# A change to a kernel

A Trainium2 kernel in raw Bass for eight cores. Each change is traced through the code before it is run; then its result is given, and at the end why.

## The inputs

From the reference program:

~~~python
kernel_name = 'mk_macaron_d2_jaxref_r8_62f761'
~~~

The reference program's inputs, by name, type and shape, before any split over the cores:

~~~text
L0_attn_x: float32 [4, 512, 128]
L0_attn_qkv_w: float32 [3072, 128]
L0_attn_out_w: float32 [128, 1024]
L0_attn_bias_p: float32 [16, 1, 1]
L0_attn_bias_a: float32 [16, 1, 1]
L0_attn_rope_freqs: float32 [32]
L0_ffn_gate_w: float32 [32, 128]
L0_ffn_gate_b: float32 [32]
L0_ffn_w1: float32 [32, 129, 512]
L0_ffn_w2: float32 [32, 513, 128]
L1_attn_Wq: float32 [128, 128]
L1_attn_Wk: float32 [128, 128]
L1_attn_Wv: float32 [128, 128]
L1_attn_Wo: float32 [128, 128]
L1_ffn_w_gate: float32 [352, 128]
L1_ffn_w_up: float32 [352, 128]
L1_ffn_w_down: float32 [128, 352]
~~~

## The kernel

This version passes the check below. Parts that the changes do not touch are left out, as marked.

~~~python
import math
from contextlib import ExitStack
import numpy as np
import concourse.bass as bass
from concourse import mybir
F32 = mybir.dt.float32
I32 = mybir.dt.int32
F32R = mybir.dt.float32r
ALU = mybir.AluOpType
ACT = mybir.ActivationFunctionType
AX = mybir.AxisListType
NCORES = 8
P = 128
B, S, D = 4, 512, 128
TB = S // P
TO = TB // 2
SO = TO * P
OWN = ((0, 3), (1, 2))
KEYS = (2 * P, 4 * P)
E, H1 = 32, 512
NJ = 4
NR = E // NJ
NC1 = H1 // P
LN_EPS = 1e-5
I4, BLK = 352, 16
I4P = 384
GR = 88
BIG = 3.0e38
WIN = S + 3 * P
NU = 8
SLOPES = [2.0 ** (-0.5 * (h + 1)) for h in range(16)]
def at(e, sem, value):
    if value <= 0:
        return
    e.wait_ge(sem, value)
class Chain:
    def __init__(self, e, sem):
        self.e, self.sem, self.n = e, sem, 0
    def __call__(self, ins):
        ins.then_inc(self.sem, 1)
        self.n += 1
        self.e.wait_ge(self.sem, self.n)
def build(nc, a, out):
    ctx = ExitStack()
    with ctx:
        def sb(name, shape, dt=F32):
            return ctx.enter_context(nc.sbuf_tensor(name, shape, dt))
        def sem(name):
            return ctx.enter_context(nc.semaphore(name))
# ... lines 50 to 71 left out
        CT = gat[:, 2, :].rearrange("p (t m) -> p t m", t=TB)
        scr = sb("scr", [P, 6, 512])
        SS = sb("SS", [P, 2, S])
        qcos = sb("qcos", [P, S])
        RB = sb("RB", [P, TB, P])
        cosT = sb("cosT", [P, S])
        sinT = sb("sinT", [P, S])
        dist = sb("dist", [P, WIN])
        Dm = sb("Dm", [P, KEYS[0] + KEYS[1]])
        parity = sb("parity", [P, 2])
# ... lines 82 to 95 left out
        PS = ctx.enter_context(nc.psum_tensor("PS", [P, 8, 512], F32))
        phase1, phase2 = ExitStack(), ExitStack()
        def own(stack, name, shape, dt=F32):
            return stack.enter_context(nc.sbuf_tensor(name, shape, dt))
# ... lines 100 to 114 left out
        PT0_odd = own(phase2, "PT0_odd", [P, 2, 4, S])
        QS0, KH0, KL0 = (QS0_even, QS0_odd), (KH0_even, KH0_odd), (KL0_even, KL0_odd)
        EARLY_V = 4
        def V0(n):
            v = W1[:, 16 * WIN + n * S:16 * WIN + (n + 1) * S] if n < EARLY_V else gat[:, 0, :]
            return v.rearrange("p (k m) -> p k m", k=4)
        LOW = (low_bits[:, 0, :], low_bits[:, 1, :])
        COSP = (qcos[:, :], kcs[:, 0, :])
        SINP = (gat[:, 3, :], kcs[:, 1, :])
        HIGH = (scr[:, 5, :], gat[:, 1, :])
        OT = gat[:, 2, :]
        PP = scr[:, 0:4, :]
        RS = scr[:, 4, :]
# ... lines 128 to 176 left out
        def end_stage(e):
            e.drain().then_inc(s_bar, 1)
        def wait_stage(e, k):
            at(e, s_bar, 5 * k)
        def barrier(e, k):
            end_stage(e)
            wait_stage(e, k)
        XN_BEFORE = (0, 4, 8, 12, 16, 20)
        def ln_dve(e, ch, l, src, tiles):
            ln_stats(e, ch, l, src, tiles)
            ln_apply(e, src, range(tiles))
        def ln_stats(e, ch, l, src, tiles):
            for t in range(tiles):
                last = e.bn_stats(st[:, t, :], src[:, t, :])
            last.then_inc(s_st, 1)
            e.wait_ge(s_st, l + 1)
            for t in range(tiles):
                last = e.bn_aggr(mv[:, t, :], st[:, t, :])
            last.then_inc(s_ln, 1)
            e.wait_ge(s_std, l + 1)
            ch(e.reciprocal(rstd[:, 0:tiles], std[:, 0:tiles]))
        def ln_apply(e, src, tiles):
            for t in tiles:
                e.tensor_scalar(xn[:, t, :], src[:, t, :], mv[:, t, 0:1], rstd[:, t:t + 1], ALU.subtract, ALU.mult).then_inc(s_xn, 1)
        def ln_table(e, l):
            e.activation(warm[:, l:l + 1], eps[:, 0:1], ACT.Sqrt)
        def ln_act(e, l, tiles):
            e.wait_ge(s_ln, l + 1)
            e.activation(std[:, 0:tiles], mv[:, 0:tiles, 1], ACT.Sqrt, bias=eps[:, 0:1]).then_inc(s_std, 1)
            e.activation(warm[:, 6 + l:7 + l], eps[:, 0:1], ACT.Silu if l in (3, 5) else ACT.Exp)
            wait_stage(e, l)
        def keep_warm(e, bank, count):
            for _ in range(count):
                e.matmul(PS[:, bank, 0:P], ident[:, :], ident[:, :], start=True, stop=True)
        def xt_pe(e, l, k):
            for t in range(TB):
                e.wait_ge(s_xn, XN_BEFORE[l] + t + 1)
                last = e.transpose(PS[:, 0, t * P:(t + 1) * P], xn[:, t, :], ident[:, :])
            last.then_inc(s_tp, 1)
        def xt_act(e, k):
            e.wait_ge(s_tp, k + 1)
            e.activation(xT[:, :], PS[:, 0, :], ACT.Copy).then_inc(s_xT, 1)
        WARM_LN, WARM_COPY, WARM_TOP8, WARM_QUANT, WARM_H, WARM_STEP = 8, 4, 14, (22, 14), (28, 10), 3
        def moe_pe(e, r, k):
            if r == 1:
                keep_warm(e, 2, WARM_LN)
            xt_pe(e, 2 * r, k)
            if r == 0:
                e.wait_ge(s_gw, 1)
            else:
                keep_warm(e, 2, WARM_COPY)
            e.wait_ge(s_xT, k + 1)
            e.matmul(PS[:, 4, :], gwTp[:, :], xT[:, :], start=True, stop=True).then_inc(s_lg, 1)
            if r == 0:
                e.wait_ge(s_ldb, 16)
                e.wait_ge(s_sl1, 1)
            e.matmul(PS[:, 1, :], sel1[:, :], b1p, start=True, stop=False, skip_group_check=True)
            e.matmul(PS[:, 3, 0:D], sel1[:, :], b2p, start=True, stop=False, skip_group_check=True)
            if r == 1:
                keep_warm(e, 2, WARM_TOP8)
            e.wait_ge(s_C, r + 1)
            for t in range(TB):
                last = e.transpose(PS[:, 5, t * P:(t + 1) * P], prob[:, t * P:(t + 1) * P], ident[:, :])
            last.then_inc(s_ctp, 1)
            keep_warm(e, 2, WARM_COPY)
            e.wait_ge(s_CT, r + 1)
            for t in range(TB):
                last = e.matmul(PS[:, 6, 0:P], xn[:, t, :], CT[:, t, :], start=(t == 0), stop=(t == TB - 1))
            last.then_inc(s_mps, 1)
            e.wait_ge(s_mT, r + 1)
            for g in range(NR):
                e.wait_ge(s_w1[g], 16 * (r + 1))
                for j in range(NJ):
                    last = e.matmul(PS[32 * j:32 * j + NR, 1, :], mTm[:, j, NR * g:NR * g + NR], w1_sb[:, NJ * g + j, :],
                                    start=False, stop=(g == NR - 1), skip_group_check=True)
            last.then_inc(s_h, 1)
            e.wait_ge(s_hg, r + 1)
            for c in range(NC1):
                last = e.transpose(PS[:, 2, c * P:(c + 1) * P], hsb[:, c::NC1], ident[:, :])
            last.then_inc(s_htp, 1)
            e.wait_ge(s_hT, r + 1)
            for g in range(NR):
                if r == 0 and g >= NR // 2:
                    keep_warm(e, 7, WARM_COPY)
                e.wait_ge(s_w2[g], 16 * (r + 1))
                for c in range(NC1):
                    for j in range(NJ):
                        last = e.matmul(PS[32 * j:32 * j + NR, 3, 0:D], hTm[:, c, j, NR * g:NR * g + NR],
                                        w2_sb[:, NJ * g + j, c, :], start=False, stop=(g == NR - 1 and c == NC1 - 1),
                                        skip_group_check=True)
            last.then_inc(s_ops, 1)
            e.wait_ge(s_o, r + 1)
            for t in range(TB):
                last = e.matmul(PS[:, 7, t * P:(t + 1) * P], prob[:, t * P:(t + 1) * P], o_sb[:, :], start=True, stop=True,
                                skip_group_check=True)
            last.then_inc(s_y0, 1)
            if r == 1:
                prep_pe(e)
        def moe_act(e, r, k):
# ... lines 276 to 279 left out
            e.wait_ge(s_ctp, r + 1)
            e.activation(gat[:, 2, :], PS[:, 5, :], ACT.Copy).then_inc(s_CT, 1)
            if r == 0:
                prep_act(e)
            e.wait_ge(s_h, r + 1)
            e.activation(hsb, PS[:, 1, :], ACT.Gelu).then_inc(s_hg, 1)
            if r == 0:
                e.wait_ge(s_pc, 1)
                e.wait_ge(s_abs, 1)
                for h in range(16):
                    e.activation(T0[:, h, :], dist[:, :], ACT.Ln, bias=1.0, scale=acol[:, h:h + 1]).then_inc(s_log, 1)
            e.wait_ge(s_ops, r + 1)
            e.activation(o_sb[:, :], PS[:, 3, 0:D], ACT.Copy).then_inc(s_o, 1)
            ln_table(e, 2 * r + 1)
            if r == 1:
                prep_copies(e)
        s_pc, s_abs = sem("attn0_bias_scales_ready"), sem("distances_ready")
        def table(e, h):
            e.wait_ge(s_log, h + 1)
            e.tensor_scalar(T0[:, h, :], T0[:, h, :], pcol[:, h:h + 1], None, ALU.mult).then_inc(s_tab, 1)
        def moe_dve(e, ch, r):
            ln_dve(e, ch, 2 * r, x, TB)
# ... lines 302 to 313 left out
            ch(e.max(top[:, :], prob))
            e.tensor_scalar(col[:, 0:1], top[:, 0:1], -1.0, None, ALU.mult).then_inc(s_nm, 1)
            e.match_replace(rest, top[:, :], prob, BIG)
            e.wait_ge(s_ex, r + 1)
# ... lines 318 to 349 left out
        MAGIC = 1.5 * 2.0 ** 22
        def quant_scale(e, ch, src, sc, ri):
            ch(e.tensor_reduce(sc, src, AX.X, ALU.max, apply_absolute_value=True))
            ch(e.tensor_scalar(sc, sc, 1.0 / 6.0, 1e-12, ALU.mult, ALU.max))
            ch(e.reciprocal(ri, sc))
        def quant_magic(e, ch, src, ri, xs, ex, m):
            ch(e.scalar_tensor_tensor(xs, src, 1.0 - 2.0 ** -22, ri, ALU.mult, ALU.mult))
            ch(e.tensor_scalar(ex, xs.bitcast(I32), 0x7F800000, None, ALU.bitwise_and))
            return e.tensor_scalar(m, ex.bitcast(F32), 1.0, MAGIC, ALU.max, ALU.mult)
        def bc(sc, nb):
            return sc.unsqueeze(2).broadcast_to([sc.shape[0], nb, BLK])
        def blocks(v):
            return v.rearrange("p (n k) -> p n k", k=BLK)
        def weight_operands(rows, nb):
            n = nb * BLK
            return q8_sc[0:rows, 0:nb], q8_ri[0:rows, 0:nb], q8_xs[0:rows, 0:n], q8_e[0:rows, 0:n], q8_m[0:rows, 0:n]
        def weight_scale(e, ch, w, rows, nb):
            sc, ri, xs, ex, m = weight_operands(rows, nb)
            quant_scale(e, ch, blocks(w), sc, ri)
            ch(quant_magic(e, ch, blocks(w), bc(ri, nb), blocks(xs), blocks(ex.bitcast(I32)), blocks(m)))
        def weight_round(e, ch, w, rows, nb):
            sc, ri, xs, ex, m = weight_operands(rows, nb)
            ch(e.tensor_tensor(xs, xs, m, ALU.add))
            ch(e.tensor_tensor(xs, xs, m, ALU.subtract))
            e.tensor_tensor(blocks(w), blocks(xs), bc(sc, nb), ALU.mult).then_inc(s_wq, 1)
        def gate_up(half):
            return wraw[0:GR, 4 * half:4 * half + 4, :].rearrange("p j d -> p (j d)"), GR, 4 * D // BLK
        def down_weight():
            return wdraw, P, I4 // BLK
# ... lines 379 to 384 left out
        UT = (TB // 2, TO // 2)
        def q_operands(r, kind, p):
            nt = UT[r]
            if kind == "x":
                src = dst = blocks(xn[:, nt * p:nt * p + nt, :].rearrange("p t d -> p (t d)"))
                n = nt * D
            else:
                src = blocks(f_h[:, p, 0:nt, :].rearrange("p t i -> p (t i)"))
                dst = f_hq[:, p, 0:nt, 0:I4].rearrange("p t (n k) -> p t n k", k=BLK)
                n = nt * I4
            return src, dst, [v[:, p, 0:n] for v in (q_xs, q_e, q_m)], [v[:, p, 0:n // BLK] for v in (q_sc, q_ri)]
        def quant_round(e, ch, r, kind, p):
# ... lines 397 to 400 left out
            if kind == "x":
                return e.tensor_tensor(dst, blocks(xs), bc(sc, nb), ALU.mult).then_inc(s_qx, 1)
            nt = UT[r]
            xb = blocks(xs).rearrange("p (t n) k -> p t n k", t=nt)
# ... lines 405 to 408 left out
        def banks(r, p, first):
            return slice(first, first + 2) if UT[r] == 2 else slice(first + p, first + p + 1)
        def h_tile(r, p, k):
            return TB * r + UT[r] * p + k
        def h_parts(r, p, k):
            return r + 1 if p == 0 else UT[0] * r + k + 1
# ... lines 415 to 455 left out
        def fp4_act(e, r, l):
            nt = UT[r]
            ln_act(e, l, 2 * nt)
            for p in range(2):
                n = 2 * r + p
                e.wait_ge(s_fxt, n + 1)
                e.activation(xT[:, nt * p * P:nt * (p + 1) * P], PS[:, 0, 0:nt * P], ACT.Copy).then_inc(s_fxT, 1)
                e.wait_ge(s_ga, n + 1)
                e.activation(f_sg[:, p, 0:nt, :], PS[:, banks(r, p, 2), 0:I4], ACT.Silu).then_inc(s_sg, 1)
# ... lines 465 to 471 left out
        def fp4_dve(e, ch, r, l, src_x):
            nt = UT[r]
            def scale(kind, p):
                src, dst, (xs, ex, mm), (sc, ri) = q_operands(r, kind, p)
                quant_scale(e, ch, src, sc, ri)
                return quant_magic(e, ch, src, bc(ri, sc.shape[-1]), blocks(xs), blocks(ex.bitcast(I32)), blocks(mm))
# ... lines 478 to 486 left out
            for p in range(2):
# ... lines 488 to 492 left out
                if p == 0:
                    scale("h", p).then_inc(s_q1, 1)
                else:
                    ch(scale("h", p))
# ... lines 497 to 505 left out
        def fp4_pool(e, ch, r):
            e.wait_ge(s_q1, r + 1)
            quant_round(e, ch, r, "h", 0)
        BOTH = ("scores_in_psum", "scores_ready", "exp_ready", "recip_ready", "recip_spread", "probsT_in_psum",
                "probsT_ready", "rsum_in_psum", "rsum_ready", "v_ready", "out_in_psum", "outT_ready", "y_in_psum")
        ONLY = (("q_in_psum", "k_in_psum", "v_in_psum", "q_rotated", "k_rotated", "q_ready", "k_ready", "q_high", "k_high",
                 "q_low", "k_low", "q_stacked", "k_stacked", "first_q0_masked", "first_q1_masked"),
                ("q_in_psum", "k_in_psum", "v_in_psum", "all_v_ready", "q_high", "k_high", "q_low", "k_low", "q_masked",
                 "probsT_ready_dve"))
        QK = ("q", "k")
        STACKED = (4 * 16, 8 * 16)
        names = {(w, n): sem(f"a{w}_{n}") for w in (0, 1) for n in BOTH + ONLY[w]}
        def g_(w, n):
            return names[(w, n)]
        HB = (2, 4)
        NB = (8, 4)
        QT = (TB, TO)
        def width(w, u):
            return S if w == 0 else KEYS[u % TO]
        def v_bank(n):
            return (2, 3, 6, 7)[n] if n < EARLY_V else 4
        PV_AT, RSUMS_AT, RSUMS_COPY_AT, OUT_AT, Y_AT = (3, 3, 6, 6), 5, 6, 0, 2
        T_LAG, EVAC_LAG = 1, 2
        PT = ((PT0_even, PT0_odd), (PT1[:, 0], PT1[:, 1]))
        LAST = tuple((((0, n // 2, 6), (n // 2, n, 4))) for n in (S, SO))
        RBW = (RB, RB1)
        DVE_EVAC = ((), (1, 5))
        def qk1_bank(n, k):
            if k == 0:
                half = (0, 0, SO, SO)[n]
                return PS[:, (5, 6, 6, 5)[n], half:half + SO]
            return PS[:, (4, 2, 4, 7)[n], :]
        def score_bank(w, U):
            return U % 2 if w == 0 or U < NU else (0, 1, 4)[U % 3]
        def wait_evac(e, w, U):
            if U < 0:
                return
            n, u = divmod(U, NU)
            late = DVE_EVAC[w]
            if u in late:
                e.wait_ge(g_(w, "probsT_ready_dve"), n * len(late) + late.index(u) + 1)
            else:
                e.wait_ge(g_(w, "probsT_ready"), n * (NU - len(late)) + sum(v not in late for v in range(u + 1)))
        def evac(e, w, n, u):
            e.wait_ge(g_(w, "probsT_in_psum"), n * NU + u + 1)
            at(e, g_(w, "out_in_psum"), n - 1)
            h, qt = u // QT[w], u % QT[w]
            nk = width(w, u) // P
            dst = PT[w][n % 2][:, h, 0:nk, qt * P:(qt + 1) * P]
            src = PS[:, 2 + u % 2, 0:nk * P].rearrange("p (k m) -> p k m", k=nk)
            if u in DVE_EVAC[w]:
                e.tensor_copy(dst, src).then_inc(g_(w, "probsT_ready_dve"), 1)
            else:
                e.activation(dst, src, ACT.Copy).then_inc(g_(w, "probsT_ready"), 1)
        def wait_stacked(e, k, n):
            at(e, g_(0, QK[k] + "_stacked"), n * STACKED[k])
        K_FIRST = PT0_odd[:, 0, 0, :]
        def q_first(h):
            return PT0_odd[:, 0, 1 + h, :]
        def att_pe(e, w):
            def scores(n, u):
                U = n * NU + u
                bank = score_bank(w, U)
                if w == 1 and U == NU:
                    e.wait_ge(g_(1, "k_low"), 3)
                else:
                    at(e, g_(w, "scores_ready"), U - 1 if w == 0 or U < NU else U - 2)
                h, qt = u // QT[w], u % QT[w]
                q0 = qt * P
                if w == 0 and n == 0:
                    if u == 0:
                        e.wait_ge(g_(0, "k_ready"), 1)
                    if qt == 0:
                        e.wait_ge(g_(0, ("first_q0_masked", "first_q1_masked")[h]), 1)
                    last = e.matmul(PS[:, bank, :], q_first(h)[:, q0:q0 + P], K_FIRST, start=True, stop=True)
                elif w == 0:
                    if u == 0:
                        for k in range(2):
                            wait_stacked(e, k, n)
                    lhs = QS0[n % 2][:, h, q0:q0 + P]
                    e.matmul(PS[:, bank, :], lhs, KH0[n % 2][:, h, :], start=True, stop=False)
                    last = e.matmul(PS[:, bank, :], lhs, KL0[n % 2][:, h, :], start=False, stop=True)
                else:
                    if n == 0 or u == 0:
                        e.wait_ge(g_(1, "q_masked"), h + 1 if n == 0 else 4 + n)
                    wd_ = width(1, u)
                    last = e.matmul(PS[:, bank, 0:wd_], QP1[:, n, h, q0:q0 + P], K4[:, n, 0:wd_], start=True, stop=True)
                last.then_inc(g_(w, "scores_in_psum"), 1)
            def proj(n, k):
                if k == 0:
                    at(e, g_(0, "v_ready"), n - 2)
                else:
                    at(e, g_(0, "rsum_ready"), n - 3)
                at(e, g_(0, QK[k] + "_rotated"), n)
                e.matmul(PS[:, 4 + k, :], wqkv[:, n, k, :], xT[:, :], start=True, stop=True).then_inc(g_(0, QK[k] + "_in_psum"), 1)
            def v_proj(n):
                if n >= EARLY_V:
                    e.wait_ge(g_(0, "q_rotated"), min(n + 3, NB[0]))
                for t in range(TB):
                    last = e.matmul(PS[:, v_bank(n), t * P:(t + 1) * P], xT[:, t * P:(t + 1) * P], wqkv[:, n, 2, :], start=True, stop=True,
                                    skip_group_check=True)
                last.then_inc(g_(0, "v_in_psum"), 1)
            def proj1(n, k):
                if (n, k) in ((2, 1), (3, 0)):
                    e.wait_ge(g_(1, QK[k] + "_low"), 1)
                rhs = (xTo, xT)[k]
                e.matmul(qk1_bank(n, k), wqk1[:, k, n, :], rhs[:, :], start=True, stop=True)\
                    .then_inc(g_(1, QK[k] + "_in_psum"), 1)
            def probs_t(n, u):
                U = n * NU + u
                wait_evac(e, w, U - 2)
                if w == 1 and n == 0:
                    keep_warm(e, 2 + u % 2, WARM_STEP)
                e.wait_ge(g_(w, "exp_ready"), U + 1)
                for k in range(width(w, u) // P):
                    last = e.transpose(PS[:, 2 + u % 2, k * P:(k + 1) * P], PP[:, u % 4, k * P:(k + 1) * P], ident[:, :])
                last.then_inc(g_(w, "probsT_in_psum"), 1)
            def pv(n, k):
                if k == 0:
                    wait_evac(e, w, (n + 1) * NU - 1)
                    if DVE_EVAC[w]:
                        wait_evac(e, w, n * NU + DVE_EVAC[w][-1])
                    e.wait_ge(g_(w, "v_ready"), n + 1)
                    at(e, g_(w, "outT_ready"), n)
                    if (w, n) == (1, 0):
                        e.wait_ge(g_(1, "q_low"), 3)
                M = P // HB[w]
                q0, q1 = (0, S) if w == 0 else (0 if k * P < KEYS[0] else P, SO)
                for h in range(HB[w]):
# ... lines 635 to 639 left out
            def rsums(n):
                e.wait_ge(g_(w, "recip_spread"), n + 1)
                at(e, g_(w, "rsum_ready"), n)
                if w == 0:
                    e.wait_ge(g_(0, "k_rotated"), min(n + 4, NB[0]))
                else:
                    e.wait_ge(g_(1, "q_low"), 4)
                for t in range(QT[w]):
                    last = e.transpose(PS[:, 5, t * P:(t + 1) * P], RBW[w][:, t, :], ident[:, :])
                last.then_inc(g_(w, "rsum_in_psum"), 1)
            def y(n):
                e.wait_ge(g_(w, "outT_ready"), n + 1)
                if (w, n) == (1, 0):
                    e.wait_ge(g_(1, "k_low"), 4)
                y_tiles(n, range(QT[w]))
            def y_tiles(n, tiles):
                rhs = wo1[:, n, :] if w == 1 else wo0[:, n, :]
                for t in tiles:
                    last = e.matmul(PS[:, 7, t * P:(t + 1) * P], OT[:, t * P:(t + 1) * P], rhs,
                                    start=(n == 0 and t == 0), stop=(n == NB[w] - 1), skip_group_check=True)
                last.then_inc(g_(w, "y_in_psum"), 1)
            N = NB[w]
            if w == 0:
                keep_warm(e, 7, 10)
                xt_pe(e, 1, 1)
                keep_warm(e, 7, WARM_COPY)
                e.wait_ge(s_ldq, 16)
                e.wait_ge(s_xT, 2)
                proj(0, 1)
                proj(0, 0)
                v_proj(0)
                v_proj(1)
                proj(1, 1)
                v_proj(2)
                v_proj(3)
                proj(1, 0)
            else:
                keep_warm(e, 7, WARM_LN)
                xt_pe(e, 4, 3)
                keep_warm(e, 7, WARM_COPY)
                e.wait_ge(s_ld1, 16 * 6)
# ... lines 681 to 690 left out
                last.then_inc(g_(1, "v_in_psum"), 1)
                proj1(3, 1)
            scores(0, 0)
            scores(0, 1)
            done = 2
            if w == 0:
                e.wait_ge(g_(0, "v_ready"), EARLY_V)
                e.wait_ge(s_ldo, 16)
            else:
                proj1(2, 1)
                proj1(3, 0)
                e.wait_ge(g_(1, "k_low"), 2)
                e.wait_ge(g_(1, "all_v_ready"), 1)
            for n in range(N):
                for u in range(NU):
                    ahead = n * NU + u + (3 if w == 1 and n * NU + u >= NU - 2 else 2)
                    while done <= min(ahead, N * NU - 1):
                        scores(done // NU, done % NU)
                        done += 1
                    if w == 0:
                        if u in (0, 2) and n + 2 < N:
                            proj(n + 2, 1 if u == 0 else 0)
                        if u == 7 and n >= EARLY_V:
                            v_proj(n)
                    for k in range(4):
                        if n >= 1 and u == PV_AT[k]:
                            pv(n - 1, k)
                    if n >= 1 and u == RSUMS_AT:
                        rsums(n - 1)
# ... lines 720 to 728 left out
            for i, (q0, q1, bank) in enumerate(LAST[w]):
                for u in (max(v for v in range(NU) if v % QT[w] < q1 // P), *DVE_EVAC[w]):
                    wait_evac(e, w, (N - 1) * NU + u)
                e.wait_ge(g_(w, "v_ready"), N)
                e.wait_ge(g_(w, "outT_ready"), N - 1)
                M = P // HB[w]
# ... lines 735 to 746 left out
        SCALED = (2, 3)
        def scaled_buffer(w):
            return lambda U: (SS, SS1)[w][:, U % SCALED[w], :]
        def att_act(e, w):
            N = NB[w]
            scaled = scaled_buffer(w)
            def exps(n, u):
                U = n * NU + u
                e.wait_ge(g_(w, "scores_ready"), U + 1)
                at(e, g_(w, "probsT_in_psum"), U - 3)
                wd_ = width(w, u)
                e.activation(PP[:, u % 4, 0:wd_], scaled(U)[:, 0:wd_], ACT.Exp, bias=nmax[:, u % 4:u % 4 + 1],
                             scale=-1.0, accum_out=sums[:, u % 4:u % 4 + 1]).then_inc(g_(w, "exp_ready"), 1)
            def rsums(n):
                e.wait_ge(g_(w, "rsum_in_psum"), n + 1)
                at(e, g_(w, "outT_ready"), n)
                e.activation(RS[:, 0:QT[w] * P], PS[:, 5, 0:QT[w] * P], ACT.Copy).then_inc(g_(w, "rsum_ready"), 1)
            def v_copy(n):
                if n > EARLY_V:
                    e.wait_ge(g_(0, "out_in_psum"), n)
                e.wait_ge(g_(0, "v_in_psum"), n + 1)
                e.activation(V0(n).rearrange("p k m -> p (k m)"), PS[:, v_bank(n), :], ACT.Copy).then_inc(g_(0, "v_ready"), 1)
            def high(n, k):
                e.wait_ge(g_(0, QK[k] + "_ready"), n + 1)
                wait_stacked(e, k, n - 1)
                if k == 1:
                    at(e, g_(0, "scores_in_psum"), (n - 1) * NU)
                e.activation(HIGH[k].bitcast(F32R), COSP[k], ACT.Copy).then_inc(g_(0, QK[k] + "_high"), 1)
            def high1(n, k):
                e.wait_ge(g_(1, QK[k] + "_in_psum"), (1, 3, 3, 4)[n] if k == 0 else (1, 2, 4, 4)[n])
                if k == 0:
                    if n == 2:
                        e.wait_ge(g_(1, "q_low"), 2)
                    e.activation(Q4[:, n, :].bitcast(F32R), qk1_bank(n, 0), ACT.Copy, scale=qscale[:, n:n + 1])\
                        .then_inc(g_(1, "q_high"), 1)
                else:
                    e.activation(K4[:, n, :], qk1_bank(n, 1), ACT.Copy).then_inc(g_(1, "k_high"), 1)
            if w == 0:
                xt_act(e, 1)
                v_copy(0)
                v_copy(1)
                e.wait_ge(g_(0, "q_ready"), 1)
                e.activation(q_first(1), COSP[0], ACT.Copy, scale=parity[:, 1:2]).then_inc(g_(0, "first_q1_masked"), 1)
                v_copy(2)
                v_copy(3)
                high(1, 1)
            else:
                xt_act(e, 3)
                for n, k in ((0, 1), (0, 0), (1, 1)):
                    high1(n, k)
                e.wait_ge(g_(1, "v_in_psum"), 1)
                e.activation(V1[:, :, :].rearrange("p t m -> p (t m)"), PS[:, 3, :], ACT.Copy).then_inc(g_(1, "all_v_ready"), 1)
                high1(1, 0)
            for n in range(N):
                for u in range(NU):
# ... lines 802 to 806 left out
                        high1(2 + u // 4, (u - 1) % 3)
                    if u == RSUMS_COPY_AT and n >= 1:
                        rsums(n - 1)
                    if w == 0:
                        if u == 0 and n > EARLY_V:
                            v_copy(n - 1)
                        for m, k in {0: {2: ((1, 0),), 5: ((2, 1),)}, 1: {0: ((2, 0),), 5: ((3, 1),), 7: ((3, 0),)}}\
                                .get(n, {5: ((n + 2, 1),), 7: ((n + 2, 0),)}).get(u, ()):
                            if m < N:
                                high(m, k)
            for u in range(NU - EVAC_LAG, NU):
                evac(e, w, N - 1, u)
                if w == 0 and u == NU - 2:
                    v_copy(N - 1)
            rsums(N - 1)
        def add(e, n, k):
            e.wait_ge(g_(0, QK[k] + "_rotated"), n + 1)
            e.tensor_tensor(K_FIRST if (n, k) == (0, 1) else COSP[k], COSP[k], SINP[k], ALU.add).then_inc(g_(0, QK[k] + "_ready"), 1)
        def low(e, n, k):
            e.wait_ge(g_(0, QK[k] + "_high"), n)
            wait_stacked(e, k, n - 1)
            e.tensor_tensor(LOW[k], COSP[k], HIGH[k], ALU.subtract).then_inc(g_(0, QK[k] + "_low"), 1)
        def att_dve(e, ch, w):
            N = NB[w]
            ns = SCALED[w]
            scaled = scaled_buffer(w)
            def recip(n, u):
                e.reciprocal(rsum[:, n % 2, u:u + 1], sums[:, u % 4:u % 4 + 1]).then_inc(g_(w, "recip_ready"), 1)
            def step(n, u):
                U = n * NU + u
                e.wait_ge(g_(w, "scores_in_psum"), U + 1)
                if U >= ns:
                    e.wait_ge(g_(w, "exp_ready"), U - ns + 1)
                    recip((U - ns) // NU, (U - ns) % NU)
                wd_ = width(w, u)
                if w == 0:
                    h, qt = u // TB, u % TB
                    u0 = 3 * P - P * qt
                    e.wait_ge(s_tab, 2 * n + h + 1)
                    bias, scale = T0[:, 2 * n + h, u0:u0 + wd_], -0.125
                else:
                    h, o = u // TO, u % TO
                    c0 = KEYS[0] * o
                    bias, scale = Dm[:, c0:c0 + wd_], -SLOPES[4 * n + h]
                e.tensor_tensor_reduce(scaled(U)[:, 0:wd_], PS[:, score_bank(w, U), 0:wd_], bias, scale=scale, scalar=BIG, op0=ALU.add,
                                       op1=ALU.min, accum_out=nmax[:, u % 4:u % 4 + 1]).then_inc(g_(w, "scores_ready"), 1)
            def out_t(n):
                e.wait_ge(g_(w, "out_in_psum"), n + 1)
                e.wait_ge(g_(w, "rsum_ready"), n + 1)
                at(e, g_(w, "y_in_psum"), n)
                wd_ = QT[w] * P
                e.tensor_tensor(OT[:, 0:wd_], PS[:, 6, 0:wd_], RS[:, 0:wd_], ALU.mult).then_inc(g_(w, "outT_ready"), 1)
            def rope(n, k, part):
                if part == 0:
                    e.wait_ge(g_(0, QK[k] + "_in_psum"), n + 1)
                    if (n, k) == (1, 0):
                        e.wait_ge(g_(0, "first_q1_masked"), 1)
                    at(e, g_(0, QK[k] + "_low"), n - 1)
                    e.tensor_tensor(COSP[k], PS[:, 4 + k, :], cosT[:, :], ALU.mult)
                elif part == 1:
                    e.tensor_tensor(SINP[k][0:64, :], PS[64:128, 4 + k, :], sinT[64:128, :], ALU.mult)
                else:
                    e.tensor_tensor(SINP[k][64:128, :], PS[0:64, 4 + k, :], sinT[0:64, :], ALU.mult)\
                        .then_inc(g_(0, QK[k] + "_rotated"), 1)
            def low1(n, k):
                e.wait_ge(g_(1, QK[k] + "_high"), n + 1)
                if k == 1:
                    e.tensor_tensor(K4[64:128, n, :], qk1_bank(n, 1)[64:128, :], K4[64:128, n, :].bitcast(F32), ALU.subtract)\
                        .then_inc(g_(1, "k_low"), 1)
                else:
                    for r0 in (32, 96):
                        last = e.scalar_tensor_tensor(Q4[r0:r0 + 32, n, :], qk1_bank(n, 0)[r0:r0 + 32, :], qscale[r0:r0 + 32, n:n + 1],
                                                      Q4[r0:r0 + 32, n, :], ALU.mult, ALU.subtract)
                    last.then_inc(g_(1, "q_low"), 1)
            def mask_first():
                e.wait_ge(g_(1, "q_low"), 1)
                for h in range(4):
                    e.tensor_scalar(QP1[:, 0, h, :], Q4[:, 0, :], hmask4[:, h:h + 1], None, ALU.mult).then_inc(g_(1, "q_masked"), 1)
            if w == 0:
                ln_dve(e, ch, 1, x, TB)
                wait_stage(e, 1)
                for k in (1, 0):
                    for part in range(3):
                        rope(0, k, part)
                    add(e, 0, k)
                e.wait_ge(g_(0, "q_ready"), 1)
                e.tensor_scalar(q_first(0), COSP[0], parity[:, 0:1], None, ALU.mult).then_inc(g_(0, "first_q0_masked"), 1)
                for part in range(3):
                    rope(1, 1, part)
                add(e, 1, 1)
            else:
                ln_dve(e, ch, 4, x, TB)
                wait_stage(e, 4)
                e.wait_ge(s_xT, 4)
                xt3, xo3 = xT[:, :].rearrange("p (t m) -> p t m", t=TB), xTo[:, :].rearrange("p (t m) -> p t m", t=TO)
                ch(e.tensor_scalar(xo3, xt3[:, 1:3, :], mine[:, 1:2], None, ALU.mult))
                e.scalar_tensor_tensor(xo3, xt3[:, 0::3, :], mine[:, 0:1], xo3, ALU.mult, ALU.add).then_inc(s_xTo, 1)
                low1(0, 1)
                low1(0, 0)
                mask_first()
            for n in range(N):
                for u in range(NU):
                    step(n, u)
                    if w == 0:
                        if n == 0 and u < 2:
                            for part in ((0,), (1, 2))[u]:
                                rope(1, 0, part)
                        k_at = 3 if n == 0 else 2
                        for k, part in {k_at: ((1, 0), (1, 1), (1, 2)), 4: ((0, 0), (0, 1)), 5: ((0, 2),)}.get(u, ()):
                            if n + 2 < N:
                                rope(n + 2, k, part)
                    if w == 1:
                        split = {0: (1, 1), 1: (1, 0), 2: (2, 0), 3: (2, 1), 5: (3, 0), 6: (3, 1)}
# ... lines 920 to 929 left out
            for u in range(NU - ns, NU):
                e.wait_ge(g_(w, "exp_ready"), (N - 1) * NU + u + 1)
                recip(N - 1, u)
            out_t(N - 2)
# ... lines 934 to 945 left out
        def att_pool(e, ch, w):
            N = NB[w]
            def spread(n):
                e.wait_ge(g_(w, "recip_ready"), (n + 1) * NU)
                at(e, g_(w, "rsum_in_psum"), n)
                shape = [P, QT[w], HB[w], P // HB[w]]
                e.tensor_tensor(RBW[w][:, :, :].rearrange("p t (h m) -> p t h m", h=HB[w]),
                                rsum[:, n % 2, 0:NU].rearrange("p (h t) -> p t h", t=QT[w]).unsqueeze(3).broadcast_to(shape),
                                one[:, 0:1].unsqueeze(2).unsqueeze(3).broadcast_to(shape), ALU.mult).then_inc(g_(w, "recip_spread"), 1)
            def masks(n):
                e.wait_ge(g_(1, "q_low"), n + 1)
                shape = [P, 4, SO]
                e.tensor_tensor(QP1[:, n, :, :], Q4[:, n, :].unsqueeze(1).broadcast_to(shape),
                                hmask4[:, :].unsqueeze(2).broadcast_to(shape), ALU.mult).then_inc(g_(1, "q_masked"), 1)
            if w == 0:
                low(e, 1, 1)
                add(e, 1, 0)
                low(e, 1, 0)
            else:
                ch(e.memset(VS1[:, :, :, :, :], 0.0))
                e.wait_ge(g_(1, "all_v_ready"), 1)
                for n in range(N):
                    e.tensor_copy(VS1[:, n, :, :, 0:8],
                                  V1[:, :, 32 * n:32 * n + 32].rearrange("p k (j d) -> p k j d", j=4)).then_inc(g_(1, "v_ready"), 1)
                    if n == 0:
                        masks(1)
# ... lines 972 to 981 left out
            spread(N - 1)
        def stacks(e, n, k, part):
            src = (HIGH[k], LOW[k])[part]
            e.wait_ge(g_(0, QK[k] + ("_high", "_low")[part]), n)
            for h in range(2):
                if k == 0:
                    p0 = 64 * part
                    e.dma_start(QS0[n % 2][p0:p0 + 64, h, :].bitcast(F32), src[h::2, :]).then_inc(g_(0, "q_stacked"), 16)
                else:
                    dst = (KH0, KL0)[part][n % 2]
                    for c in (0, 64):
                        e.dma_start(dst[c:c + 64, h, :].bitcast(F32), src[h::2, :]).then_inc(g_(0, "k_stacked"), 16)
        def att0_sp(e):
            done = 0
            for n in range(1, NB[0]):
# ... lines 997 to 1000 left out
                while done < NR - 2 and (done + 1) * NJ * H1 <= heads * WIN:
                    e.wait_ge(g_(0, "scores_ready"), heads * TB)
                    w1_load(e, done)
                    done += 1
            e.wait_ge(g_(0, "out_in_psum"), EARLY_V)
            w1_load(e, NR - 1)
            for g in range(done, NR - 3):
                e.wait_ge(g_(0, "scores_ready"), -(-(g + 1) * NJ * H1 // WIN) * TB)
                w1_load(e, g)
            e.wait_ge(g_(0, "q_ready"), NB[0])
            e.dma_start(wdraw, a["wdn"]).then_inc(s_ldd, 16)
            for k in range(2):
# ... lines 1013 to 1032 left out
        def fp4_load(e, half):
            e.dma_start(wraw[0:GR, 4 * half:4 * half + 4, :], a["wgu"][half].rearrange("(j p) d -> p j d", p=GR)).then_inc(s_ldg[half], 16)
        def w1_load(e, g):
            n = NJ * H1
            e.dma_start(W1[:, n * g:n * (g + 1)], a["w1"][g]).then_inc(s_w1[g], 16)
        def w2_load(e, g):
            n = NJ * NC1 * D
            e.dma_start(W2[:, n * g:n * (g + 1)], a["w2"][g]).then_inc(s_w2[g], 16)
        def consts_pool(e, ch):
# ... lines 1042 to 1048 left out
            e.tensor_copy(sel1[:, :].rearrange("p (j b) -> p j b", j=NJ)[:, :, 0:NR],
                          ident[0:E, 0:E].rearrange("p (r j) -> p j r", j=NJ)).then_inc(s_sl1, 1)
            e.iota(cosT[:, :], [[1, S]], base=0, channel_multiplier=0, allow_small_or_imprecise_dtypes=True).then_inc(s_io, 1)
            ch(e.iota(dist[:, :], [[1, WIN]], base=-3 * P, channel_multiplier=-1, allow_small_or_imprecise_dtypes=True))
            for c in range(2):
# ... lines 1054 to 1061 left out
        TWO_PI = 2.0 * math.pi
# ... lines 1063 to 1065 left out
        RND = 1.5 * 2.0 ** 23
# ... lines 1067 to 1089 left out
            def window(start, w):
                cut = WIN // 2
                if start < cut < start + w:
                    return [(0, cut - start, d1[:, 0, start:cut]), (cut - start, w, d1[:, 1, 0:start + w - cut])]
                c = start // cut
                return [(0, w, d1[:, c, start - c * cut:start - c * cut + w])]
# ... lines 1096 to 1105 left out
        def prep_copies(e):
            for i, (bank, dst) in enumerate(((6, wd[:, :, :].rearrange("p c m -> p (c m)")), (2, wgu[:, I4:]), (1, wgu[:, 0:I4]))):
                e.wait_ge(s_wtp, i + 1)
                e.activation(dst, PS[:, bank, 0:dst.shape[-1]], ACT.Copy).then_inc(s_wcp, 1)
        def prep_act(e):
            e.wait_ge(s_d1, 2)
            e.activation(dist[:, :], dist[:, :], ACT.Abs).then_inc(s_abs, 1)
            e.wait_ge(s_trig, 1)
            e.activation(cosT[:, :], scr[:, 0, :], ACT.Sin).then_inc(s_trg, 1)
            e.activation(sinT[:, :], scr[:, 2, :], ACT.Sin).then_inc(s_trg, 1)
        def prep_pe(e):
            e.wait_ge(s_wq, 1)
            for c in range(3):
                last = e.transpose(PS[:, 6, c * P:(c + 1) * P], wdraw_p[:, c * P:(c + 1) * P], ident[:, :])
            last.then_inc(s_wtp, 1)
            for half, bank in ((1, 2), (0, 1)):
                e.wait_ge(s_wq, 3 - half)
                for j in range(4):
                    last = e.transpose(PS[:, bank, j * GR:(j + 1) * GR], wraw[0:GR, 4 * half + j, :], ident[0:GR, 0:GR])
                last.then_inc(s_wtp, 1)
# ... lines 1126 to 1217 left out
def kernel(**inputs):
# ... lines 1219 to 1227 left out
    wqk1 = _np.stack([_np.tile(t[w].reshape(D, 4, 1, 32), (1, 1, 4, 1)).reshape(D, 4, P) for w in ("L1_attn_Wq", "L1_attn_Wk")])
# ... lines 1229 to 1241 left out
    cst = _np.concatenate([
        t["L0_ffn_gate_w"].T, _np.zeros((P, 2), _np.float32),
        _np.tile(t["L0_attn_bias_a"].reshape(1, 16), (P, 1)), _np.tile(t["L0_attn_bias_p"].reshape(1, 16), (P, 1)),
        qscale, _np.tile(_np.repeat(t["L0_attn_rope_freqs"], 2), 2).reshape(P, 1), gate_b.reshape(P, 1)], axis=1)
# ... lines 1246 to 1252 left out
    aps = {k[3:]: nc.dram_tensor(k, v.shape, _mybir.dt.from_np(v.dtype), kind="ExternalInput").ap() for k, v in maps[0].items()}
    out = nc.dram_tensor("out", (TO, P, D), F32, kind="ExternalOutput").ap()
# ... lines 1255 to 1262 left out
~~~

## The check

Each version is built for the chip and then run in the instruction-level simulator with its race detector on. The run must end, and the outputs must be finite and agree with the reference within bounds. A version can fail by a data race, a semaphore race, a deadlock, NaN or inf, wrong values, a read of memory that it has not written, or a refusal by the build. The simulator fills memory that was never written with NaN and refuses most reads of bytes that still belong to an earlier tile.

## Change 1, to the kernel above

~~~diff
--- before.py
+++ after.py
@@ -216,7 +216,7 @@
         def xt_act(e, k):
             e.wait_ge(s_tp, k + 1)
             e.activation(xT[:, :], PS[:, 0, :], ACT.Copy).then_inc(s_xT, 1)
-        WARM_LN, WARM_COPY, WARM_TOP8, WARM_QUANT, WARM_H, WARM_STEP = 8, 4, 14, (22, 14), (28, 10), 3
+        WARM_LN, WARM_COPY, WARM_TOP8, WARM_QUANT, WARM_H = 8, 4, 14, (22, 14), (18, 10)
         def moe_pe(e, r, k):
             if r == 1:
                 keep_warm(e, 2, WARM_LN)
@@ -509,7 +509,8 @@
         BOTH = ("scores_in_psum", "scores_ready", "exp_ready", "recip_ready", "recip_spread", "probsT_in_psum",
                 "probsT_ready", "rsum_in_psum", "rsum_ready", "v_ready", "out_in_psum", "outT_ready", "y_in_psum")
         ONLY = (("q_in_psum", "k_in_psum", "v_in_psum", "q_rotated", "k_rotated", "q_ready", "k_ready", "q_high", "k_high",
-                 "q_low", "k_low", "q_stacked", "k_stacked", "first_q0_masked", "first_q1_masked"),
+                 "q_low", "k_low", "q_stacked", "k_stacked", "first_q0_masked", "first_q1_masked", "q_cos", "k_cos",
+                 "q_swapped", "k_swapped"),
                 ("q_in_psum", "k_in_psum", "v_in_psum", "all_v_ready", "q_high", "k_high", "q_low", "k_low", "q_masked",
                  "probsT_ready_dve"))
         QK = ("q", "k")
@@ -562,6 +563,10 @@
         K_FIRST = PT0_odd[:, 0, 0, :]
         def q_first(h):
             return PT0_odd[:, 0, 1 + h, :]
+        def cos_part(n, k):
+            return PT0_odd[:, 1, 2 - 2 * k, :] if n == 0 else COSP[k]
+        def sin_part(n, k):
+            return PT0_odd[:, 1, 3 - 2 * k, :] if n == 0 else SINP[k]
         def att_pe(e, w):
             def scores(n, u):
                 U = n * NU + u
@@ -596,7 +601,11 @@
                     at(e, g_(0, "v_ready"), n - 2)
                 else:
                     at(e, g_(0, "rsum_ready"), n - 3)
-                at(e, g_(0, QK[k] + "_rotated"), n)
+                if (n, k) == (1, 1):
+                    e.wait_ge(g_(0, "k_cos"), 1)
+                    e.wait_ge(g_(0, "k_swapped"), 1)
+                else:
+                    at(e, g_(0, QK[k] + "_rotated"), n)
                 e.matmul(PS[:, 4 + k, :], wqkv[:, n, k, :], xT[:, :], start=True, stop=True).then_inc(g_(0, QK[k] + "_in_psum"), 1)
             def v_proj(n):
                 if n >= EARLY_V:
@@ -613,10 +622,8 @@
                     .then_inc(g_(1, QK[k] + "_in_psum"), 1)
             def probs_t(n, u):
                 U = n * NU + u
+                e.wait_ge(g_(w, "exp_ready"), U + 1)
                 wait_evac(e, w, U - 2)
-                if w == 1 and n == 0:
-                    keep_warm(e, 2 + u % 2, WARM_STEP)
-                e.wait_ge(g_(w, "exp_ready"), U + 1)
                 for k in range(width(w, u) // P):
                     last = e.transpose(PS[:, 2 + u % 2, k * P:(k + 1) * P], PP[:, u % 4, k * P:(k + 1) * P], ident[:, :])
                 last.then_inc(g_(w, "probsT_in_psum"), 1)
@@ -625,7 +632,7 @@
                     wait_evac(e, w, (n + 1) * NU - 1)
                     if DVE_EVAC[w]:
                         wait_evac(e, w, n * NU + DVE_EVAC[w][-1])
-                    e.wait_ge(g_(w, "v_ready"), n + 1)
+                    e.wait_ge(g_(w, "v_ready"), max(n + 1, EARLY_V) if w == 0 else n + 1)
                     at(e, g_(w, "outT_ready"), n)
                     if (w, n) == (1, 0):
                         e.wait_ge(g_(1, "q_low"), 3)
@@ -668,10 +675,8 @@
                 proj(0, 1)
                 proj(0, 0)
                 v_proj(0)
+                proj(1, 1)
                 v_proj(1)
-                proj(1, 1)
-                v_proj(2)
-                v_proj(3)
                 proj(1, 0)
             else:
                 keep_warm(e, 7, WARM_LN)
@@ -694,7 +699,7 @@
             scores(0, 1)
             done = 2
             if w == 0:
-                e.wait_ge(g_(0, "v_ready"), EARLY_V)
+                e.wait_ge(g_(0, "v_ready"), 2)
                 e.wait_ge(s_ldo, 16)
             else:
                 proj1(2, 1)
@@ -710,6 +715,8 @@
                     if w == 0:
                         if u in (0, 2) and n + 2 < N:
                             proj(n + 2, 1 if u == 0 else 0)
+                        if n == 0 and u in (1, 3):
+                            v_proj(2 + u // 2)
                         if u == 7 and n >= EARLY_V:
                             v_proj(n)
                     for k in range(4):
@@ -766,6 +773,10 @@
                     e.wait_ge(g_(0, "out_in_psum"), n)
                 e.wait_ge(g_(0, "v_in_psum"), n + 1)
                 e.activation(V0(n).rearrange("p k m -> p (k m)"), PS[:, v_bank(n), :], ACT.Copy).then_inc(g_(0, "v_ready"), 1)
+            def swap(n, k):
+                e.wait_ge(g_(0, QK[k] + "_in_psum"), n + 1)
+                e.activation(sin_part(n, k)[0:64, :], PS[64:128, 4 + k, :], ACT.Copy)
+                e.activation(sin_part(n, k)[64:128, :], PS[0:64, 4 + k, :], ACT.Copy).then_inc(g_(0, QK[k] + "_swapped"), 1)
             def high(n, k):
                 e.wait_ge(g_(0, QK[k] + "_ready"), n + 1)
                 wait_stacked(e, k, n - 1)
@@ -783,13 +794,13 @@
                     e.activation(K4[:, n, :], qk1_bank(n, 1), ACT.Copy).then_inc(g_(1, "k_high"), 1)
             if w == 0:
                 xt_act(e, 1)
+                swap(0, 1)
                 v_copy(0)
+                swap(1, 1)
+                e.wait_ge(g_(0, "q_ready"), 1)
+                e.activation(q_first(1), cos_part(0, 0), ACT.Copy, scale=parity[:, 1:2]).then_inc(g_(0, "first_q1_masked"), 1)
                 v_copy(1)
-                e.wait_ge(g_(0, "q_ready"), 1)
-                e.activation(q_first(1), COSP[0], ACT.Copy, scale=parity[:, 1:2]).then_inc(g_(0, "first_q1_masked"), 1)
-                v_copy(2)
-                v_copy(3)
-                high(1, 1)
+                swap(1, 0)
             else:
                 xt_act(e, 3)
                 for n, k in ((0, 1), (0, 0), (1, 1)):
@@ -810,7 +821,9 @@
                     if w == 0:
                         if u == 0 and n > EARLY_V:
                             v_copy(n - 1)
-                        for m, k in {0: {2: ((1, 0),), 5: ((2, 1),)}, 1: {0: ((2, 0),), 5: ((3, 1),), 7: ((3, 0),)}}\
+                        if n == 0 and u in (2, 4):
+                            v_copy(1 + u // 2)
+                        for m, k in {0: {0: ((1, 1),), 2: ((1, 0),), 5: ((2, 1),)}, 1: {0: ((2, 0),), 5: ((3, 1),), 7: ((3, 0),)}}\
                                 .get(n, {5: ((n + 2, 1),), 7: ((n + 2, 0),)}).get(u, ()):
                             if m < N:
                                 high(m, k)
@@ -819,9 +832,15 @@
                 if w == 0 and u == NU - 2:
                     v_copy(N - 1)
             rsums(N - 1)
+        SWAPPED = ((0, 1), (1, 1), (1, 0))
         def add(e, n, k):
             e.wait_ge(g_(0, QK[k] + "_rotated"), n + 1)
-            e.tensor_tensor(K_FIRST if (n, k) == (0, 1) else COSP[k], COSP[k], SINP[k], ALU.add).then_inc(g_(0, QK[k] + "_ready"), 1)
+            e.tensor_tensor(K_FIRST if (n, k) == (0, 1) else cos_part(n, k), cos_part(n, k), sin_part(n, k),
+                            ALU.subtract if (n, k) in SWAPPED else ALU.add).then_inc(g_(0, QK[k] + "_ready"), 1)
+        def sin_pool(e, n, k):
+            e.wait_ge(g_(0, QK[k] + "_swapped"), 1 if k == 0 else n + 1)
+            e.wait_ge(g_(0, QK[k] + "_cos"), 1 if k == 0 else n + 1)
+            e.tensor_tensor(sin_part(n, k), sin_part(n, k), sinT[:, :], ALU.mult).then_inc(g_(0, QK[k] + "_rotated"), 1)
         def low(e, n, k):
             e.wait_ge(g_(0, QK[k] + "_high"), n)
             wait_stacked(e, k, n - 1)
@@ -859,15 +878,16 @@
             def rope(n, k, part):
                 if part == 0:
                     e.wait_ge(g_(0, QK[k] + "_in_psum"), n + 1)
-                    if (n, k) == (1, 0):
-                        e.wait_ge(g_(0, "first_q1_masked"), 1)
                     at(e, g_(0, QK[k] + "_low"), n - 1)
-                    e.tensor_tensor(COSP[k], PS[:, 4 + k, :], cosT[:, :], ALU.mult)
+                    e.tensor_tensor(cos_part(n, k), PS[:, 4 + k, :], cosT[:, :], ALU.mult)
                 elif part == 1:
-                    e.tensor_tensor(SINP[k][0:64, :], PS[64:128, 4 + k, :], sinT[64:128, :], ALU.mult)
+                    e.tensor_tensor(sin_part(n, k)[0:64, :], PS[64:128, 4 + k, :], sinT[64:128, :], ALU.mult)
                 else:
-                    e.tensor_tensor(SINP[k][64:128, :], PS[0:64, 4 + k, :], sinT[0:64, :], ALU.mult)\
+                    e.tensor_tensor(sin_part(n, k)[64:128, :], PS[0:64, 4 + k, :], sinT[0:64, :], ALU.mult)\
                         .then_inc(g_(0, QK[k] + "_rotated"), 1)
+            def cos_only(n, k):
+                e.wait_ge(g_(0, QK[k] + "_in_psum"), n + 1)
+                e.tensor_tensor(cos_part(n, k), PS[:, 4 + k, :], cosT[:, :], ALU.mult).then_inc(g_(0, QK[k] + "_cos"), 1)
             def low1(n, k):
                 e.wait_ge(g_(1, QK[k] + "_high"), n + 1)
                 if k == 1:
@@ -885,15 +905,14 @@
             if w == 0:
                 ln_dve(e, ch, 1, x, TB)
                 wait_stage(e, 1)
-                for k in (1, 0):
-                    for part in range(3):
-                        rope(0, k, part)
-                    add(e, 0, k)
+                cos_only(0, 1)
+                for part in range(3):
+                    rope(0, 0, part)
+                add(e, 0, 0)
                 e.wait_ge(g_(0, "q_ready"), 1)
-                e.tensor_scalar(q_first(0), COSP[0], parity[:, 0:1], None, ALU.mult).then_inc(g_(0, "first_q0_masked"), 1)
-                for part in range(3):
-                    rope(1, 1, part)
-                add(e, 1, 1)
+                e.tensor_scalar(q_first(0), cos_part(0, 0), parity[:, 0:1], None, ALU.mult).then_inc(g_(0, "first_q0_masked"), 1)
+                cos_only(1, 1)
+                cos_only(1, 0)
             else:
                 ln_dve(e, ch, 4, x, TB)
                 wait_stage(e, 4)
@@ -908,9 +927,8 @@
                 for u in range(NU):
                     step(n, u)
                     if w == 0:
-                        if n == 0 and u < 2:
-                            for part in ((0,), (1, 2))[u]:
-                                rope(1, 0, part)
+                        if n == 0 and u == 0:
+                            add(e, 1, 1)
                         k_at = 3 if n == 0 else 2
                         for k, part in {k_at: ((1, 0), (1, 1), (1, 2)), 4: ((0, 0), (0, 1)), 5: ((0, 2),)}.get(u, ()):
                             if n + 2 < N:
@@ -958,8 +976,12 @@
                 e.tensor_tensor(QP1[:, n, :, :], Q4[:, n, :].unsqueeze(1).broadcast_to(shape),
                                 hmask4[:, :].unsqueeze(2).broadcast_to(shape), ALU.mult).then_inc(g_(1, "q_masked"), 1)
             if w == 0:
+                sin_pool(e, 0, 1)
+                add(e, 0, 1)
+                sin_pool(e, 1, 1)
+                sin_pool(e, 1, 0)
+                add(e, 1, 0)
                 low(e, 1, 1)
-                add(e, 1, 0)
                 low(e, 1, 0)
             else:
                 ch(e.memset(VS1[:, :, :, :, :], 0.0))
~~~

### Trace

1. The diff, hunk by hunk.
- Constants: `WARM_STEP` goes, and `WARM_H` becomes (18, 10).
- Names: semaphores `q_cos`, `k_cos`, `q_swapped`, `k_swapped` are added.
- `cos_part`/`sin_part`: for n=0 they are slices [1, 0..3] of `PT0_odd`; otherwise `COSP`/`SINP`.
- `proj(1,1)`: waits on `k_cos` and `k_swapped` instead of `k_rotated`.
- `probs_t`: the two waits swap and the warm matmuls go.
- `pv`: w=0 waits for `v_ready` of at least 4.
- PE prologue: `v_proj(2)` and `v_proj(3)` (banks 6, 7) move into the loop at n=0, u=1 and 3.
- ACT: `swap` copies PSUM bank 4+k to `sin_part` with halves exchanged; `v_copy(2)`, `v_copy(3)` and `high(1,1)` move into the loop.
- Pool: `sin_pool` multiplies by `sinT`; `add(0,1)` moves here.
- DVE: `cos_only` replaces `rope` for (0,1), (1,1) and (1,0); `add(1,1)` moves to u=0.

2. Is the arithmetic kept? The old rows 0:64 were `PS[64:128] * sinT[64:128]`, then added. The new rows are `PS[64:128] * sinT[0:64]`, then subtracted. They agree if the two halves of `sinT` are negatives of each other. A rotary table with its sign folded in has that form, and `add` subtracts exactly for the three `SWAPPED` pairs; (0,0) still uses `rope` and adds. The table's lines are left out, so the sign is consistent but not confirmed by printed code.

3. Semaphore counts.
- `k_cos` and `k_swapped` reach 2, from (0,1) and (1,1). `q_cos` and `q_swapped` reach 1, from (1,0); `sin_pool` waits for 1 when k=0 and n+1 when k=1, which matches.
- `k_rotated`: Pool gives 1 and 2. `rope(2,1)` on DVE gives 3 only after `proj(2,1)`, which waits for 2.
- `q_rotated`: DVE gives 1, and `proj(1,0)` waits for it; `sin_pool(1,0)` then gives 2.
- `k_ready`: Pool's `add(0,1)` gives 1. `add(1,1)` follows `step(0,0)`, which needs `scores(0,0)`, which waited for `k_ready` 1. The increments on two engines are ordered.

4. Can the prologue deadlock? PE runs proj(0,1), proj(0,0), v_proj(0), then proj(1,1). That last one needs `cos_only(0,1)` and `swap(0,1)`, the first w=0 attention work on each queue after normalisation and the xT copy. ACT then does v_copy(0) and swap(1,1), and waits for `q_ready`, supplied by DVE before `cos_only(1,1)`. `proj(1,0)` needs `q_rotated` 1, from `rope(0,0)`. Pool's chain needs `k_cos` 2 and `k_swapped` 2; both arrive without scores. `add(1,1)` then finds `k_rotated` 2. No cycle appears.

5. Moved V projections. At u=1, `2 + u // 2` is 2; at u=3 it is 3. ACT's `1 + u // 2` at u=2 and 4 gives 2 and 3. PE issues each without waiting for its copy. Banks 6 and 7 are next needed by `pv` from n=1 and by `y` from n=2, and `max(n + 1, EARLY_V)` requires all four copies first. Banks 2 and 3 are free for `probs_t` after `wait_ge(v_ready, 2)`. Parts of these loops are left out, but the printed waits close the bank reuse.

6. Buffers. `cos_part(0,·)` and `sin_part(0,·)` occupy `PT0_odd[:,1,0..3]`, disjoint from `K_FIRST` and `q_first` in [:,0,0..2]. The first n=1 evacuation follows n=0 scores, which follow `k_ready` and the masks, so these reads are done. The removed `first_q1_masked` wait protected `COSP[0]`; its reader now uses `PT0_odd`, so that hazard is gone. `rope(2,k)` still waits for `low` 1, reached after `add(1,k)` and `high(1,k)`. Pool operands are SBUF only, which is legal.

7. PSUM reuse against PE. `proj(1,1)` overwrites bank 5 only after `k_cos` 1 and `k_swapped` 1; `proj(2,k)` waits for rotated 2, and `sin_pool` waited for both readers. Matmul against reader is closed.

8. Are the two readers ordered with each other? `swap(0,1)` on ACT waits only for `k_in_psum` 1, then reads `PS[64:128, 5, :]` and `PS[0:64, 5, :]`. `cos_only(0,1)` on DVE waits for the same `k_in_psum` 1 and reads `PS[:, 5, :]` on all partitions. Neither waits for `k_cos` or `k_swapped` of the other. The same matmul increment releases both, so ACT and DVE read the same bank and quadrants together. The Trainium skill's PSUM page says two engines on one bank and quadrant at once collide, ScalarE read with VectorE read included, and that the readers mostly get wrong data.

9. Does a later wait close it? `sin_pool` joins the two signals only afterwards, on Pool. `proj(1,1)` joins them on PE. Neither precedes the reads. The pattern repeats for (1,1) on bank 5 and (1,0) on bank 4, though queue positions may separate those in time. By contrast, `high1` has `if n == 2: e.wait_ge(g_(1, "q_low"), 2)`: it reads the half of bank 6 beside the half that `low1(1,0)` reads on DVE, and its Q4 slice is separate. That wait serves ACT/DVE separation in one bank. The removed `rope` code had DVE as the sole reader of banks 4 and 5.

10. Weighing. Counts, progress, reuse and buffers hold on the printed lines; the sign of `sinT` rests on unseen code. The fault met first is the unordered pair of reads of bank 5 by `swap(0,1)` and `cos_only(0,1)`, released by one increment. The remaining doubt is whether the race detector treats read against read as a bank conflict. The forecast is a PSUM bank conflict.

Verdict before the run: it fails with a data race (chance of passing: 36 in 100).

### Result

The version failed with a data race.

~~~text
PsumBankConflict: PSUM bank conflict (core 0): Activation READ(PS) and the earlier DVE READ(PS) both use PSUM bank 5, partitions 64-95, and nothing orders them: the earlier instruction is DVE instruction #82 and engine Activation is only synchronized with DVE instructions through #81.
Prior Instruction I-3269 : DVE TensorTensor wait:S[a0_k_in_psum]>=1 out=[dt.float32@PT0_odd_set+2048:[[4096, 128], [1, 512]]] in=[dt.float32@PS_set+2560:[[4096, 128], [1, 512]], dt.float32@cosT_set:[[512, 128], [1, 512]]] op=AluOpType.mult  update:S[a0_k_cos]++1
Current Instruction I-469 : ACT Activation wait:S[a0_k_in_psum]>=1 out=[dt.float32@PT0_odd_set+2560:[[4096, 64], [1, 512]]] in=[dt.float32@PS_set+264704:[[4096, 64], [1, 512]], 0, 1, 0] func=ActivationFunctionType.Copy 
~~~

## Trying a fix

Step 8 found it: DVE #82 is `cos_only(0, 1)`, the Activation READ is `swap(0, 1)` on bank 5, partitions 64-95, and both wait only for `k_in_psum` 1. `swap` needs the matching cosine count, for (1, 1) and (1, 0) too.

~~~diff
--- before.py
+++ after.py
@@ -776,4 +776,5 @@
             def swap(n, k):
                 e.wait_ge(g_(0, QK[k] + "_in_psum"), n + 1)
+                e.wait_ge(g_(0, QK[k] + "_cos"), 1 if k == 0 else n + 1)
                 e.activation(sin_part(n, k)[0:64, :], PS[64:128, 4 + k, :], ACT.Copy)
                 e.activation(sin_part(n, k)[64:128, :], PS[0:64, 4 + k, :], ACT.Copy).then_inc(g_(0, QK[k] + "_swapped"), 1)
~~~

The counts are `k_cos` 1 and 2 and `q_cos` 1, so each of the three swaps follows the DVE read of its bank. DVE needs no swap before `cos_only(0, 1)`, and `proj(1, 1)` needs only the first swap, so no cycle forms. `proj(1, 1)`, `proj(2, 1)` and `proj(2, 0)` still follow both readers. The remaining risk is the unprinted sign of `sinT` or another conflict hidden behind the first. Chance of passing: 83 in 100.

The patched version passed the check.

The run confirms that DVE before ACT, for all three pairs, satisfies the check in the simulator; it was not run on a chip. The patch cures the fault and keeps the change. What it gives up is that ACT's in-order queue now waits for each cosine product. The waits for (1, 1) and (1, 0) were not tested alone, so their need is not proven. The pass also bears out the sign of `sinT` there.

## Why change 1 failed

The deciding rule is in the Trainium skill's PSUM page: two engines may not access one bank and quadrant at once, two reads included. A shared wait on the producing matmul orders each reader after the write, and neither after the other.

In the passing kernel DVE alone read banks 4 and 5 here, through the three parts of `rope`, so its own queue kept those reads apart.

By that page a chip would be harmed too: overlapping ScalarE and VectorE reads raise `PSUM_COLLISION`, and colliding readers mostly return wrong data. On a chip: not run.

The trace in hindsight. Step 8 decided it, and step 9 rightly found no later wait that separates the two readers.

The result settles the doubt of step 10: the detector does count a read against a read. Step 9's pairs (1,1) and (1,0) are not named by the message; the patched version orders both. The sign of `sinT` in step 2 rested on left-out lines; the patched version's pass settles it for the simulator.

To carry over. When a change gives a PSUM bank a second reader on another engine, check that a semaphore orders the two readers with each other, since a shared wait on the producing matmul leaves their reads of one bank and quadrant free to collide.
